# A change to a kernel

A Trainium2 kernel in raw Bass. Each change is traced through the code before it is run; then its result is given, and at the end why.

## The inputs

From the reference program:

~~~python
kernel_name = 'mk_macaron_d1_jaxref_r8_44e826'
~~~

The reference program's inputs, by name, type and shape:

~~~text
L0_attn_x: float32 [1, 2048, 128]
L0_attn_Wq: float32 [128, 128]
L0_attn_bq: float32 [128]
L0_attn_Wk: float32 [128, 128]
L0_attn_bk: float32 [128]
L0_attn_Wv: float32 [128, 128]
L0_attn_bv: float32 [128]
L0_attn_Wo: float32 [128, 128]
L0_attn_bo: float32 [128]
L0_ffn_ln1_w: float32 [128]
L0_ffn_ln2_w: float32 [128]
L0_ffn_wq: float32 [128, 128]
L0_ffn_wk: float32 [128, 64]
L0_ffn_wv: float32 [128, 64]
L0_ffn_wo: float32 [128, 128]
L0_ffn_router_w: float32 [128, 8]
L0_ffn_w_gate: float32 [8, 128, 448]
L0_ffn_w_up: float32 [8, 128, 448]
L0_ffn_w_down: float32 [8, 448, 128]
~~~

## The kernel

This version passes the check below. Parts that the changes do not touch are left out, as marked.

~~~python
import numpy as np
import concourse.bass as bass
from concourse import mybir
F32 = mybir.dt.float32
BF16 = mybir.dt.bfloat16
I32 = mybir.dt.int32
ALU = mybir.AluOpType
ACT = mybir.ActivationFunctionType
AX = mybir.AxisListType
T, D = 2048, 128
TT = T // 128
H, HD = 16, 8
HPG = 4
NG = H // HPG
CH = 512
NC = T // CH
TPC = CH // 128
KROWS = 96
GUARD = 9 * HD
E, M = 8, 448
MC, MR = 4, 112
NLAYER = 3
SCALE = float(1.0 / np.sqrt(np.float32(HD)))
MASKED = -1e30
ONES = float(np.array([0x3F803F80], np.uint32).view(np.float32)[0])
LN_EPS, RMS_EPS = 1e-5, 1e-6
W_Q, W_QR, W_K, W_KR, W_V = range(5)
V_LN1, V_BV, V_BO, V_LN2 = range(4)
TOPK = 2
NSLOT = (TOPK * T + E * 127) // 128
ROW = D + 2
SB, MB = 3, 3
BULK = 2 * NC
PB = 3
MD = 4
XR, OR = 8, 4
# ... lines 37 to 58 left out
        kind, j, at = late.pop(0)
# ... lines 60 to 140 left out
def macaron_kernel(nc, x_in, w5, b4, vecs, wo_w, rope, router, w_gate, w_up, w_down, out):
    def sb(name, shape, dt=F32):
        return nc.alloc_sbuf_tensor(name, shape, dt)
    xs = sb("xs", [128, TT, D])
    x1 = sb("x1", [128, TT, D])
    hT = sb("hT", [128, T])
# ... lines 147 to 150 left out
    rtab = probs[:, :, :, :].rearrange("p a h t -> p a (h t)")
    onat = sb("onat", [128, TT, D])
    arena = sb("arena", [128, 11 * CH])
    hn = onat
    def tmp(n):
        return arena[:, n * CH:(n + 1) * CH]
    otf = sb("otf", [128, 2, CH])
    rec = sb("rec", [128, 2, CH])
    w5s = otf[:, :, :].rearrange("p a t -> p (a t)")[:, 0:5 * D].rearrange("p (w d) -> p w d", w=5)
    b4s = sb("b4s", [128, 4])
    vbc = sb("vbc", [128, 4, D])
    wos = sb("wos", [128, D])
    rts = sb("rts", [128, E])
    wgs = sb("wgs", [128, E, M])
    wus = sb("wus", [128, E, M])
    wds = sb("wds", [128, E, MC, D])
    pay = arena[:, 0:TOPK * TT * ROW].rearrange("p (k t c) -> p k t c", k=TOPK, c=ROW)
# ... lines 168 to 177 left out
    before = sb("before", [128, E, E])
# ... lines 179 to 190 left out
    stats = sb("stats", [128, TT, 6])
    mv = sb("mv", [128, TT, 2])
    rst = sb("rst", [128, 4, TT])
# ... lines 194 to 200 left out
    ps = nc.alloc_psum_tensor("ps", [128, 8, CH], F32)
# ... lines 202 to 205 left out
    qsplit = nc.dram_tensor("qsplit", [3, 128, T], BF16, kind="Internal").ap()
    ksplit = nc.dram_tensor("ksplit", [5, 128, T], BF16, kind="Internal").ap()
    guard = nc.dram_tensor("guard", [MD, 3, 16, 128], BF16, kind="Internal").ap()
    sent = nc.dram_tensor("sent", [NSLOT * 128, ROW], F32, kind="Internal").ap()
    results = nc.dram_tensor("results", [TOPK * T, D], F32, kind="Internal").ap()
    weights_loaded = nc.alloc_semaphore("weights_loaded")
    sems = []
    def sem(name):
        s = nc.alloc_semaphore(name)
        sems.append(s)
        return s
    x_loaded = sem("x_loaded")
    const_ready = sem("const_ready")
    dve_s = sem("dve_s")
    pool_s = sem("pool_s")
    variance_ready = sem("variance_ready")
    roots_ready = sem("roots_ready")
    normed = sem("normed")
    tokens_turned = sem("tokens_turned")
    tokens_copied = sem("tokens_copied")
    projected = sem("projected")
    terms_ready = sem("terms_ready")
    rotated = sem("rotated")
# ... lines 229 to 235 left out
    params_loaded = sem("params_loaded")
    guard_zeroed = sem("guard_zeroed")
    output_zeroed = sem("output_zeroed")
    chunk_loaded = [sem(f"chunk_loaded{c}") for c in range(NC)]
# ... lines 240 to 250 left out
    output_copied = sem("output_copied")
    output_normalised = sem("output_normalised")
    dve_core_s = sem("dve_core_s")
    dve_router_s = sem("dve_router_s")
    residual_added = sem("residual_added")
    squares_ready = sem("squares_ready")
    root_ready = sem("root_ready")
    h2_ready = sem("h2_ready")
    h2_turned = sem("h2_turned")
    h2_copied = sem("h2_copied")
    logits_ready = sem("logits_ready")
    logits_shifted = sem("logits_shifted")
    logits_exp = sem("logits_exp")
# ... lines 264 to 288 left out
    def parts(i):
        return pbuf[i % PB].bitcast(BF16).rearrange("p (l t) -> p l t", l=3)
# ... lines 291 to 294 left out
    def load_operands(sp, g, cols, done):
        b, heads, rows = g % 2, slice(g * HPG, (g + 1) * HPG), 3 * HD
        for r in range(3):
            for src, at, dst in ((qsplit, 0, qa), (ksplit, r * HD, ka)):
                sp.dma_start(dst[r * rows:(r + 1) * rows, b, :, cols],
                             src.rearrange("l (i h) t -> (l i) h t", h=H)[at:at + rows, heads, cols]
                             ).then_inc(done, 16)
    def guard_rows(b):
        return qa[64:96, b, :, :].rearrange("p h t -> p (h t)").bitcast(F32)
    def key_guard(b):
        return ka[64:96, b, :, :].rearrange("p h t -> p (h t)").bitcast(F32)
    with nc.Block() as block:
        @block.sync
        def _(sp):
            sp.dma_start(xs[:, :, :], x_in.rearrange("(t p) d -> p t d", p=128)).then_inc(x_loaded, 16)
            sp.wait_ge(x_loaded, 16)
        @block.gpsimd
        def _(pool):
            pool.memset(key_guard(1), ONES).then_inc(pool_s, 1)
            pool.wait_ge(pool_s, 1)
            n = 1
            for tile, value in ((identf, 0.0), (identb, 0.0), (mask_rows, 0.0)):
                pool.memset(tile[:, :], value).then_inc(pool_s, 1)
                n += 1
            pool.iota(revi[:, :], pattern=[[-1, E]], base=E, channel_multiplier=0).then_inc(pool_s, 1)
            pool.iota(inti[:, 0:NSLOT], pattern=[[1, NSLOT]], base=0, channel_multiplier=0).then_inc(pool_s, 1)
            pool.iota(inti[:, NSLOT:], pattern=[[128, TT]], base=0, channel_multiplier=0).then_inc(pool_s, 1)
            pool.iota(rowid[:, :, :], pattern=[[T, TOPK], [128, TT]], base=0, channel_multiplier=1).then_inc(pool_s, 1)
            pool.memset(padrow[:, :], 0.0).then_inc(pool_s, 1)
            pool.memset(below[:, :], 0.0).then_inc(pool_s, 1)
            pool.memset(ones[:, :], 1.0).then_inc(pool_s, 1)
            pool.memset(before[:, :, :], 0.0).then_inc(pool_s, 1)
            pool.wait_ge(pool_s, n + 8)
            pool.iota(padrow[:, D + 1:D + 2].bitcast(I32), pattern=[[0, 1]], base=TOPK * T,
                      channel_multiplier=1).then_inc(const_ready, 1)
            pool.affine_select(out=below[:, :], in_=below[:, :], compare_op=ALU.is_ge, fill=1.0,
                               base=0, pattern=[[-1, 128]], channel_multiplier=1).then_inc(const_ready, 1)
            pool.affine_select(out=before[:, :, :], in_=before[:, :, :], compare_op=ALU.is_ge, fill=1.0,
                               base=0, pattern=[[-1, E], [1, E]], channel_multiplier=0).then_inc(const_ready, 1)
            pool.tensor_copy(jstep[:, :], inti[:, 0:NSLOT]).then_inc(const_ready, 1)
            pool.tensor_copy(kstep[:, :], inti[:, NSLOT:]).then_inc(const_ready, 1)
            for tile in (identf, identb):
                pool.affine_select(out=tile[:, :], in_=tile[:, :], compare_op=ALU.not_equal, fill=1.0,
                                   base=0, pattern=[[-1, 128]], channel_multiplier=1).then_inc(const_ready, 1)
            pool.affine_select(out=mask_rows[:, :], in_=mask_rows[:, :], compare_op=ALU.is_ge, fill=MASKED,
                               base=0, pattern=[[-1, 128]], channel_multiplier=1).then_inc(const_ready, 1)
            pool.tensor_copy(rev[:, :], revi[:, :]).then_inc(const_ready, 1)
            pool.wait_ge(const_ready, 9)
        @block.vector
        def _(dve):
            dve.memset(vv[:, :, :, :], 1.0).then_inc(dve_s, 1)
            dve.memset(key_guard(0), ONES).then_inc(dve_s, 1)
            dve.wait_ge(dve_s, 2)
    nc.all_engine_barrier(sems_to_clear=all_sems)
    with nc.Fori(0, NLAYER) as layer:
        with nc.Block() as block:
            @block.sync
            def _(sp):
                one = bass.ds(layer, 1)
                sp.dma_start(w5s[:, :, :], w5[one].rearrange("o p w d -> (o p) w d")).then_inc(params_loaded, 16)
                sp.dma_start(b4s[:, :], b4[one].rearrange("o p w -> (o p) w")).then_inc(params_loaded, 16)
                sp.dma_start(vbc[:, :, :].rearrange("p v d -> p (v d)"),
                             vecs[one].broadcast_to([128, 4 * D])).then_inc(params_loaded, 16)
                sp.dma_start(wos[:, :], wo_w[one].rearrange("o p d -> (o p) d")).then_inc(params_loaded, 16)
                sp.dma_start(rtab, rope[one].rearrange("o p a t -> (o p) a t")).then_inc(params_loaded, 16)
                def load_first(c):
                    for i in (2 * c, 2 * c + 1):
                        sp.wait_ge(parts_stored[i % PB], stored(i))
                    load_operands(sp, 0, slice(c * CH, (c + 1) * CH), chunk_loaded[c])
                sp.wait_ge(guard_zeroed, 2)
                for c in range(NC):
                    cols = slice(c * CH, (c + 1) * CH)
                    sp.wait_ge(part2_ready, 2 * c + 1)
                    sp.dma_start(qsplit[:, :, cols].rearrange("l p t -> p l t"), parts(2 * c)).then_inc(parts_stored[2 * c % PB], 16)
                    sp.wait_ge(part2_ready, 2 * c + 2)
                    sp.dma_start(ksplit[0:3, :, cols].rearrange("l p t -> p l t"),
                                 parts(2 * c + 1)).then_inc(parts_stored[(2 * c + 1) % PB], 16)
                    sp.dma_start(ksplit[3:5, :, cols].rearrange("l p t -> p l t"),
                                 parts(2 * c + 1)[:, 0:2, :]).then_inc(parts_stored[(2 * c + 1) % PB], 16)
                    if c:
                        load_first(c - 1)
                load_first(NC - 1)
                load_operands(sp, 1, slice(0, T), group_loaded[1])
                bulk = [(rts[:, :], router), (wgs[:, :, :], w_gate.rearrange("e d m -> d e m")),
                        (wus[:, :, :], w_up.rearrange("e d m -> d e m")),
                        (wds[0:MR, :, :, :], w_down.rearrange("e (c p) d -> p e c d", p=MR))]
                for ev in events:
                    if ev[0] == "maxout":
                        j = ev[1]
# ... lines 384 to 391 left out
                        if BULK <= j < BULK + len(bulk):
                            dst, src = bulk[j - BULK]
                            with sp.If(layer == 0):
                                sp.dma_start(dst, src).then_inc(weights_loaded, 16)
                        elif j == BULK + len(bulk):
                            sp.dma_start(sent.rearrange("(j p) c -> p j c", p=128),
                                         padrow[:, :].rearrange("p (o c) -> p o c", o=1).broadcast_to([128, NSLOT, ROW])
                                         ).then_inc(sent_reset, 16)
                    elif ev[0] == "reload" and ev[1] + 2 < NG:
                        sp.wait_ge(guard_zeroed, ev[1] + 3)
                        load_operands(sp, ev[1] + 2, slice(0, T), group_loaded[ev[1] + 2])
                sp.wait_ge(sent_reset, 16)
            @block.vector
            def _(dve):
                n = [0]
                def link(ins):
                    n[0] += 1
                    ins.then_inc(dve_s, 1)
                    dve.wait_ge(dve_s, n[0])
                for t in range(TT):
                    ins = dve.bn_stats(stats[:, t, :], xs[:, t, :])
                link(ins)
                for t in range(TT):
                    ins = dve.bn_aggr(mv[:, t, :], stats[:, t, :])
                link(ins)
                dve.tensor_scalar(rst[:, 0, :], mv[:, :, 1], LN_EPS, None, ALU.add).then_inc(variance_ready, 1)
                dve.wait_ge(roots_ready, 1)
                link(dve.reciprocal(rst[:, 0, :], rst[:, 0, :]))
                for t in range(TT):
                    ins = dve.tensor_scalar(x1[:, t, :], xs[:, t, :], mv[:, t, 0:1], rst[:, 0, t:t + 1],
                                            ALU.subtract, ALU.mult)
                link(ins)
                for t in range(TT):
                    ins = dve.tensor_tensor_reduce(hn[:, t, :], x1[:, t, :], x1[:, t, :], 1.0, 0.0,
                                                   ALU.mult, ALU.add, rst[:, 1, t:t + 1])
                link(ins)
                dve.tensor_scalar(rst[:, 1, :], rst[:, 1, :], 1.0 / D, RMS_EPS, ALU.mult, ALU.add).then_inc(variance_ready, 1)
                dve.wait_ge(roots_ready, 2)
                link(dve.reciprocal(rst[:, 1, :], rst[:, 1, :]))
                with dve.If(layer == 1):
                    dve.memset(rst[:, 3, :], 1.0).then_inc(dve_s, 1)
                with dve.If(layer != 1):
                    dve.tensor_copy(rst[:, 3, :], rst[:, 1, :]).then_inc(dve_s, 1)
                n[0] += 1
                dve.wait_ge(dve_s, n[0])
                dve.wait_ge(params_loaded, 80)
                def norms(c):
                    for t in range(TPC * c, TPC * (c + 1)):
                        ins = dve.tensor_scalar(x1[:, t, :], xs[:, t, :], mv[:, t, 0:1], rst[:, 0, t:t + 1],
                                                ALU.subtract, ALU.mult)
                    link(ins)
                    for t in range(TPC * c, TPC * (c + 1)):
                        dve.scalar_tensor_tensor(hn[:, t, :], x1[:, t, :], rst[:, 3, t:t + 1], vbc[:, V_LN1, :],
                                                 ALU.mult, ALU.mult).then_inc(normed, 1)
                norms(0)
                norms(1)
                def remainder(i):
                    dve.wait_ge(part0_ready, i + 1)
                    dve.tensor_tensor(tmp(6 + i % 2), tmp(4 + i % 2), parts(i)[:, 0, :], ALU.subtract).then_inc(remainder_ready, 1)
                for c in range(NC):
                    cols = slice(c * CH, (c + 1) * CH)
                    for which in (0, 1):
                        i = 2 * c + which
                        if i >= 2:
                            dve.wait_ge(rotated, i - 1)
                        for k in (0, 1):
                            dve.wait_ge(projected, 2 * i + k + 1)
                            dve.scalar_tensor_tensor(tmp(2 * (i % 2) + k), ps[:, 2 + 2 * which + k, :],
                                                     b4s[:, 2 * which + k:2 * which + k + 1], rtab[:, k, cols],
                                                     ALU.add, ALU.mult).then_inc(terms_ready, 1)
                        if i:
                            if i >= 3:
# ... lines 464 to 468 left out
                    dve.tensor_tensor(vv[:, TPC * c:TPC * (c + 1), :, 0:HD],
                                      ps[:, 6 + c % 2, :].rearrange("p (t h d) -> p t h d", t=TPC, h=H),
                                      vbc[:, V_BV:V_BV + 1, :].rearrange("p o (h d) -> p o h d", h=H).broadcast_to(
                                          [128, TPC, H, HD]), ALU.add).then_inc(values_ready, 1)
                dve.wait_ge(part2_ready, 2 * NC - 2)
                remainder(2 * NC - 1)
                dve.wait_ge(rotated, 2 * NC)
                dve.wait_ge(values_ready, NC)
                dve.memset(ps[:, 6:8, :], 0.0).then_inc(output_zeroed, 1)
                mi = 0
                n = [0]
                def link(ins):
                    n[0] += 1
                    ins.then_inc(dve_core_s, 1)
                    dve.wait_ge(dve_core_s, n[0])
                for ev in events:
# ... lines 485 to 502 left out
                    elif kind == "maxout":
# ... lines 504 to 507 left out
                        link(dve.tensor_copy(m3[:, j % MD, 0, :], src))
                        dve.tensor_tensor(mr, src, m3[:, j % MD, 0, :], ALU.subtract).then_inc(filler_used, 1)
                        dve.wait_ge(filler_used, mi)
                        link(dve.tensor_copy(m3[:, j % MD, 1, :], mr))
                        dve.tensor_tensor(m3[:, j % MD, 2, :], mr, m3[:, j % MD, 1, :],
                                          ALU.subtract).then_inc(guard_split, 1)
                    elif kind == "normalise":
                        j = ev[1]
# ... lines 516 to 518 left out
                        dve.tensor_tensor(
                            onat[:, TPC * c:TPC * (c + 1), 32 * g:32 * g + 32].rearrange("p q (h i) -> p q h i", i=HD),
                            turned[:, :, :, 0:HD], rden[:, :, :, :].broadcast_to([128, TPC, HPG, HD]),
                            ALU.mult).then_inc(filler_used, 1)
                        dve.wait_ge(filler_used, mi)
                        dve.engine_nop().then_inc(output_normalised, 1)
                    elif kind == "turn":
                        c = ev[1]
                        dve.tensor_copy(hT[:, c * CH:(c + 1) * CH], ps[:, bank, :]).then_inc(filler_used, 1)
                    elif kind == "project":
                        c = ev[1]
                        rows = slice(TPC * c, TPC * (c + 1))
                        y = rec[:, 0, :].rearrange("p (t d) -> p t d", d=D)
                        dve.tensor_tensor(y, ps[:, bank, :].rearrange("p (t d) -> p t d", d=D),
                                          vbc[:, V_BO:V_BO + 1, :].broadcast_to([128, TPC, D]),
                                          ALU.add).then_inc(filler_used, 1)
                        dve.wait_ge(filler_used, mi)
                        with dve.If(layer == 1):
                            dve.tensor_tensor(xs[:, rows, :], xs[:, rows, :], y, ALU.add).then_inc(residual_added, 1)
                        with dve.If(layer != 1):
                            dve.tensor_tensor(x1[:, rows, :], x1[:, rows, :], y, ALU.add).then_inc(residual_added, 1)
                        dve.wait_ge(residual_added, c + 1)
                        for k in range(TPC):
                            t = TPC * c + k
                            ins = dve.tensor_tensor_reduce(rec[:, 1, k * D:(k + 1) * D], x1[:, t, :], x1[:, t, :],
                                                           1.0, 0.0, ALU.mult, ALU.add, rst[:, 2, t:t + 1])
                        link(ins)
            @block.gpsimd
            def _(pool):
                for b in (0, 1):
                    pool.memset(guard_rows(b), 0.0).then_inc(guard_zeroed, 1)
                pool.wait_ge(guard_zeroed, 2)
                def third(i):
                    pool.wait_ge(part1_ready, i + 1)
                    pool.tensor_tensor(parts(i)[:, 2, :], tmp(6 + i % 2), parts(i)[:, 1, :],
                                       ALU.subtract).then_inc(part2_ready, 1)
                for i in range(2 * NC):
                    pool.wait_ge(terms_ready, 2 * i + 2)
                    if i >= 2:
                        pool.wait_ge(remainder_ready, i - 1)
                    pool.tensor_tensor(tmp(4 + i % 2), tmp(2 * (i % 2)), tmp(2 * (i % 2) + 1),
                                       ALU.add).then_inc(rotated, 1)
                    if i:
                        third(i - 1)
                third(2 * NC - 1)
                pool.wait_ge(part2_ready, 2 * NC)
                for ev in events:
                    if ev[0] == "scores":
                        _, s, j, kt, h = ev
                        if kt >= TPC * chunks[j][1] and h == HPG - 1:
                            pool.wait_ge(probs_ready, HPG * (s + 1))
                            own = probs[:, s % 2, :, 0:128]
                            pool.affine_select(out=own, in_=own, compare_op=ALU.is_ge, fill=0.0, base=0,
                                               pattern=[[0, HPG], [1, 128]], channel_multiplier=-1
                                               ).then_inc(masked, 1)
                    elif ev[0] == "reload" and ev[1] + 2 < NG:
                        pool.wait_ge(scores_ready, group_end(ev[1]))
                        pool.wait_ge(masked, TPC * NC * (ev[1] + 1) + TPC)
                        pool.memset(guard_rows(ev[1] % 2), 0.0).then_inc(guard_zeroed, 1)
                        pool.wait_ge(guard_zeroed, ev[1] + 3)
            @block.scalar
            def _(act):
                act.wait_ge(variance_ready, 1)
                act.activation(rst[:, 0, :], rst[:, 0, :], ACT.Sqrt).then_inc(roots_ready, 1)
                act.wait_ge(variance_ready, 2)
                act.activation(rst[:, 1, :], rst[:, 1, :], ACT.Sqrt).then_inc(roots_ready, 1)
                def second(i):
                    act.wait_ge(remainder_ready, i + 1)
                    act.activation(parts(i)[:, 1, :], tmp(6 + i % 2), ACT.Copy).then_inc(part1_ready, 1)
                def turned(c):
                    act.wait_ge(tokens_turned, c + 1)
                    act.activation(hT[:, c * CH:(c + 1) * CH], ps[:, c % 2, :], ACT.Copy).then_inc(tokens_copied, 1)
                turned(0)
                for c in range(NC):
                    if c + 1 < NC:
                        turned(c + 1)
                    for i in (2 * c, 2 * c + 1):
                        act.wait_ge(rotated, i + 1)
                        if i >= PB:
                            act.wait_ge(parts_stored[i % PB], stored(i - PB))
                        act.activation(parts(i)[:, 0, :], tmp(4 + i % 2), ACT.Copy).then_inc(part0_ready, 1)
                        if i:
                            second(i - 1)
                second(2 * NC - 1)
                for ev in events:
                    if ev[0] == "scores":
                        _, s, j, kt, h = ev
                        g, c = chunks[j]
                        n = CH - max(0, kt - TPC * c) * 128
                        u = HPG * s + h
                        if s >= 2 and h == 0:
                            act.wait_ge(values_weighted, s - 1)
                        act.wait_ge(scores_ready, u + 1)
                        act.activation(probs[:, s % 2, h, 0:n], ps[:, u % SB, 0:n], ACT.Exp,
                                       scale=SCALE).then_inc(probs_ready, 1)
                    elif ev[0] == "evacuate":
                        j = ev[1]
                        act.wait_ge(values_weighted, sum(TPC * (c + 1) for _, c in chunks[:j + 1]))
                        if j >= 2:
                            act.wait_ge(output_normalised, j - 1)
                        act.activation(otf[:, j % 2, :], ps[:, 6 + j % 2, :], ACT.Copy).then_inc(output_copied, 1)
            @block.tensor
            def _(pe):
                def turn_tokens(c):
                    for k in range(TPC):
                        t = TPC * c + k
                        pe.wait_ge(normed, t + 1)
                        if c >= 2:
                            pe.wait_ge(tokens_copied, c - 1)
                        ins = pe.transpose(ps[:, c % 2, k * 128:(k + 1) * 128], hn[:, t, :], identf[:, :])
                    ins.then_inc(tokens_turned, 1)
                turn_tokens(0)
                for c in range(NC):
                    if c + 1 < NC:
                        turn_tokens(c + 1)
                    pe.wait_ge(tokens_copied, c + 1)
                    pe.wait_ge(params_loaded, 80)
                    for w in range(4):
                        if c:
                            pe.wait_ge(terms_ready, 4 * (c - 1) + w + 1)
                        pe.matmul(ps[:, 2 + w, :], w5s[:, w, :], hT[:, c * CH:(c + 1) * CH],
                                  start=True, stop=True).then_inc(projected, 1)
                    if c >= 2:
# ... lines 642 to 646 left out
                    ins.then_inc(values_projected, 1)
                pe.wait_ge(terms_ready, 4 * NC)
                pe.wait_ge(values_ready, NC)
                mi = 0
                pe.wait_ge(output_zeroed, 1)
                for ev in events:
# ... lines 653 to 658 left out
                    if kind == "rowmax":
# ... lines 660 to 662 left out
                        if qt == 0 and h0 == 0 and (kc == 0 or c == 0):
                            pe.wait_ge(group_loaded[g] if g else chunk_loaded[c], 16 * 6)
                        tile = TPC * c + qt
                        n = min(CH, (tile + 1) * 128 - kc * CH)
# ... lines 667 to 731 left out
        with nc.Block() as block:
            @block.tensor
            def _(pe):
                with pe.If(layer != 1):
                    for c in range(NC):
                        if c >= 2:
                            pe.wait_ge(h2_copied, c - 1)
                        for k in range(TPC):
                            t = TPC * c + k
                            pe.wait_ge(h2_ready, t + 1)
                            ins = pe.transpose(ps[:, 4 + c % 2, k * 128:(k + 1) * 128], pay[:, 0, t, 0:D], identf[:, :])
                        ins.then_inc(h2_turned, 1)
                    pe.wait_ge(weights_loaded, 64)
                    for t in range(TT):
                        pe.wait_ge(h2_copied, t // TPC + 1)
                        ins = pe.matmul(ps[:, 6, t * E:(t + 1) * E], hT[:, t * 128:(t + 1) * 128], rts[:, :],
                                        start=True, stop=True)
                    ins.then_inc(logits_ready, 1)
                    pe.wait_ge(taken_ready, 1)
                    taken = gw[:, 5, :, :].rearrange("p t e -> p (t e)")
                    pe.matmul(ps[:, 7, 0:TT * E], below[:, :], taken, start=True, stop=True)
                    pe.matmul(ps[:, 7, TT * E:2 * TT * E], ones[:, :], taken, start=True, stop=True).then_inc(ranks_ready, 1)
            @block.scalar
            def _(act):
                with act.If(layer != 1):
                    act.wait_ge(squares_ready, 1)
                    act.activation(rst[:, 2, :], rst[:, 2, :], ACT.Sqrt).then_inc(root_ready, 1)
                    for c in range(NC):
                        act.wait_ge(h2_turned, c + 1)
                        act.activation(hT[:, c * CH:(c + 1) * CH], ps[:, 4 + c % 2, :], ACT.Copy).then_inc(h2_copied, 1)
                    act.wait_ge(logits_shifted, 1)
                    act.activation(gw[:, 0, :, :], gw[:, 0, :, :], ACT.Exp).then_inc(logits_exp, 1)
            @block.vector
            def _(dve):
                with dve.If(layer != 1):
                    n = [0]
                    def link(ins):
                        n[0] += 1
                        ins.then_inc(dve_router_s, 1)
                        dve.wait_ge(dve_router_s, n[0])
                    dve.tensor_scalar(rst[:, 2, :], rst[:, 2, :], 1.0 / D, RMS_EPS, ALU.mult, ALU.add).then_inc(squares_ready, 1)
                    dve.wait_ge(root_ready, 1)
                    link(dve.reciprocal(rst[:, 3, :], rst[:, 2, :]))
                    for t in range(TT):
                        dve.scalar_tensor_tensor(pay[:, 0, t, 0:D], x1[:, t, :], rst[:, 3, t:t + 1], vbc[:, V_LN2, :],
                                                 ALU.mult, ALU.mult).then_inc(h2_ready, 1)
                    dve.wait_ge(logits_ready, 1)
                    lg = ps[:, 6, 0:TT * E].rearrange("p (t e) -> p t e", e=E)
# ... lines 780 to 783 left out
                    link(dve.tensor_reduce(gs[:, 0, :], lg, axis=AX.X, op=ALU.max))
                    dve.tensor_tensor(gw[:, 0, :, :], lg, wide(0), ALU.subtract).then_inc(logits_shifted, 1)
                    dve.wait_ge(logits_exp, 1)
                    link(dve.tensor_reduce(gs[:, 1, :], gw[:, 0, :, :], axis=AX.X, op=ALU.add))
# ... lines 788 to 797 left out
                    pick(gw[:, 3, :, :], gw[:, 4, :, :], 4, 3)
                    dve.tensor_tensor(gw[:, 5, :, :], gw[:, 2, :, :], gw[:, 4, :, :], ALU.add).then_inc(taken_ready, 1)
                    link(dve.tensor_tensor(gs[:, 5, :], gs[:, 2, :], gs[:, 4, :], ALU.add))
                    link(dve.reciprocal(gs[:, 0, :], gs[:, 5, :]))
# ... lines 802 to 840 left out
            def _(pool):
                with pool.If(layer != 1):
                    pool.wait_ge(h2_ready, TT)
                    for k in range(TOPK):
                        pool.tensor_copy(pay[:, k, :, D + 1].bitcast(I32), rowid[:, k, :])
                    pool.tensor_copy(pay[:, 1, :, 0:D], pay[:, 0, :, 0:D])
        with nc.Block() as block:
            @block.gpsimd
            def _(pool):
                with pool.If(layer != 1):
                    for k in range(TOPK):
                        for t in range(TT):
                            pool.indirect_dma_start(sent, bass.IndirectOffsetOnAxis(ap=posi[:, k, t:t + 1], axis=0),
                                                    pay[:, k, t, :], None).then_inc(rows_sent, 16)
                    for u in range(NSLOT):
                        pool.wait_ge(out_copied, u + 1)
                        pool.indirect_dma_start(
                            results,
                            bass.IndirectOffsetOnAxis(ap=xring[:, u % XR, D + 1:D + 2].bitcast(I32), axis=0),
                            obuf[:, u % OR, :], None, bounds_check=TOPK * T - 1,
                            oob_is_err=False).then_inc(results_stored[u % OR], 16)
                    pool.wait_ge(rows_sent, 16 * TOPK * TT)
                    for k in range(OR):
                        pool.wait_ge(results_stored[k], 16 * len(range(k, NSLOT, OR)))
                    pool.dma_reset(swdge_sems)
            @block.sync
            def _(sp):
                with sp.If(layer != 1):
                    sp.wait_ge(rows_sent, 16 * TOPK * TT)
                    for u in range(NSLOT):
                        if u >= XR:
                            v = u - XR
                            sp.wait_ge(results_stored[v % OR], 16 * (v // OR + 1))
                        sp.dma_start(xring[:, u % XR, :], sent[u * 128:(u + 1) * 128, :]).then_inc(tile_loaded[u % XR], 16)
                    for k in range(OR):
                        sp.wait_ge(results_stored[k], 16 * len(range(k, NSLOT, OR)))
                    for c in range(NC):
                        for k in range(TOPK):
                            rows = slice(k * T + c * CH, k * T + (c + 1) * CH)
                            sp.dma_start(arena[:, rows].rearrange("p (t d) -> p t d", d=D),
                                         results[rows, :].rearrange("(t p) d -> p t d", p=128)
                                         ).then_inc(results_loaded[c], 16)
# ... lines 883 to 925 left out
            def _(act):
                def copy_turned(u):
                    act.wait_ge(tile_turned, u + 1)
                    if u >= 2:
                        act.wait_ge(gate_up_ready, 2 * (u - 1))
                    act.activation(xt[:, u % 2, :], ps[:, 7, 0:128], ACT.Copy).then_inc(tile_copied, 1)
                with act.If(layer != 1):
                    copy_turned(0)
                    for i in range(NSLOT + 1):
                        if i + 1 < NSLOT:
                            copy_turned(i + 1)
                        if i < NSLOT:
                            act.wait_ge(gate_up_ready, 2 * i + 1)
                            if i >= 2:
                                act.wait_ge(act_ready, i - 1)
                            act.activation(sgb[i % 2], ps[:, 2 * (i % 2), 0:M], ACT.Silu).then_inc(silu_ready, 1)
                        if i:
                            u = i - 1
                            act.wait_ge(act_turned, u + 1)
                            if u >= 2:
                                act.wait_ge(down_ready, u - 1)
                            act.activation(atb[u % 2], ps[0:MR, 4 + u % 2, :].rearrange("p (c t) -> p c t", c=MC),
                                           ACT.Copy).then_inc(act_copied, 1)
            @block.vector
            def _(dve):
                with dve.If(layer != 1):
                    for i in range(NSLOT + 2):
                        if i < NSLOT:
                            dve.wait_ge(tile_loaded[i % XR], 16 * (i // XR + 1))
                            dve.wait_ge(silu_ready, i + 1)
                            dve.wait_ge(gate_up_ready, 2 * i + 2)
                            if i >= 2:
                                dve.wait_ge(act_turned, i - 1)
                            dve.scalar_tensor_tensor(acb[i % 2], sgb[i % 2], xring[:, i % XR, D:D + 1],
                                                     ps[:, 2 * (i % 2) + 1, 0:M], ALU.mult, ALU.mult).then_inc(act_ready, 1)
                        if i >= 2:
                            u = i - 2
                            dve.wait_ge(down_ready, u + 1)
                            if u >= OR:
                                dve.wait_ge(results_stored[u % OR], 16 * (u // OR))
                            dve.tensor_copy(obuf[:, u % OR, :], ps[:, 6, 0:D]).then_inc(out_copied, 1)
                    n = 0
                    for c in range(NC):
                        dve.wait_ge(results_loaded[c], 16 * TOPK)
                        x1c = x1[:, TPC * c:TPC * (c + 1), :].rearrange("p t d -> p (t d)")
                        xsc = xs[:, TPC * c:TPC * (c + 1), :].rearrange("p t d -> p (t d)")
                        for k in range(TOPK):
                            dve.tensor_tensor(x1c, x1c, arena[:, k * T + c * CH:k * T + (c + 1) * CH],
                                              ALU.add).then_inc(sum_ready, 1)
                            n += 1
                            dve.wait_ge(sum_ready, n)
                        dve.scalar_tensor_tensor(xsc, x1c, 0.5, xsc, ALU.mult, ALU.add)
        nc.all_engine_barrier(sems_to_clear=all_sems)
    with nc.Block() as block:
        @block.sync
        def _(sp):
            sp.dma_start(out.rearrange("(t p) d -> p t d", p=128), xs[:, :, :]).then_inc(x_loaded, 16)
            sp.wait_ge(x_loaded, 16)
def rotary_tables():
    i = np.arange(HD // 2, dtype=np.float32)
# ... lines 986 to 996 left out
def kernel(**inputs):
# ... lines 998 to 1007 left out
    ffn5 = np.stack([fq, fq[:, other_half], fk, fk[:, other_half], fv], 1)
    aq, ak, av = v[a + "Wq"].T, v[a + "Wk"].T, v[a + "Wv"].T
    att5 = np.stack([aq, aq, ak, ak, av], 1)
    zero, one = np.zeros(D, np.float32), np.ones(D, np.float32)
    b_ffn = np.stack([zero] * 4, 1)
    b_att = np.stack([v[a + "bq"], v[a + "bq"], v[a + "bk"], v[a + "bk"]], 1)
    v_ffn = np.concatenate([v[f + "ln1_w"], zero, zero, v[f + "ln2_w"]])
    v_att = np.concatenate([one, v[a + "bv"], v[a + "bo"], one])
    wo_f, wo_a = v[f + "wo"], v[a + "Wo"].T
    by_dim = np.arange(H * HD).reshape(H, HD).T.reshape(-1)
    def turned(w):
        return np.concatenate([w[:, :4][:, :, by_dim], w[:, 4:]], 1)
    ffn5, att5, b_att = turned(ffn5), turned(att5), b_att[by_dim]
    arrays = {
        "x_in": v[a + "x"].reshape(T, D),
        "w5": np.stack([ffn5, att5, ffn5]),
        "b4": np.stack([b_ffn, b_att, b_ffn]),
        "vecs": np.stack([v_ffn, v_att, v_ffn]),
        "wo_w": np.stack([wo_f, wo_a, wo_f]),
        "rope": rotary_tables(),
        "router": v[f + "router_w"],
        "w_gate": v[f + "w_gate"],
        "w_up": v[f + "w_up"],
# ... lines 1031 to 1034 left out
    args = [nc.dram_tensor(k, b.shape, mybir.dt.from_np(b.dtype), kind="ExternalInput").ap() for k, b in arrays.items()]
    out = nc.dram_tensor("out", (T, D), F32, kind="ExternalOutput").ap()
# ... lines 1037 to 1040 left out
~~~

## The check

Each version is built for the chip and then run in the instruction-level simulator with its race detector on. The run must end, and the outputs must be finite and agree with the reference within bounds. A version can fail by a data race, a semaphore race, a deadlock, NaN or inf, wrong values, a read of memory that it has not written, or a refusal by the build. The simulator fills memory that was never written with NaN and refuses most reads of bytes that still belong to an earlier tile.

## Change 1, to the kernel above

~~~diff
--- before.py
+++ after.py
@@ -25,7 +25,8 @@
 ONES = float(np.array([0x3F803F80], np.uint32).view(np.float32)[0])
 LN_EPS, RMS_EPS = 1e-5, 1e-6
 W_Q, W_QR, W_K, W_KR, W_V = range(5)
-V_LN1, V_BV, V_BO, V_LN2 = range(4)
+V_BV, V_BO, V_LN2 = range(3)
+C_LN1, C_MUL, C_ADD = 4, 5, 6
 TOPK = 2
 NSLOT = (TOPK * T + E * 127) // 128
 ROW = D + 2
@@ -157,8 +158,8 @@
     otf = sb("otf", [128, 2, CH])
     rec = sb("rec", [128, 2, CH])
     w5s = otf[:, :, :].rearrange("p a t -> p (a t)")[:, 0:5 * D].rearrange("p (w d) -> p w d", w=5)
-    b4s = sb("b4s", [128, 4])
-    vbc = sb("vbc", [128, 4, D])
+    b4s = sb("b4s", [128, 7])
+    vbc = sb("vbc", [128, 3, D])
     wos = sb("wos", [128, D])
     rts = sb("rts", [128, E])
     wgs = sb("wgs", [128, E, M])
@@ -219,6 +220,9 @@
     dve_s = sem("dve_s")
     pool_s = sem("pool_s")
     variance_ready = sem("variance_ready")
+    table_loaded = [sem(f"table_loaded{c}") for c in range(NC)]
+    x1_ready = sem("x1_ready")
+    stats_ready = sem("stats_ready")
     roots_ready = sem("roots_ready")
     normed = sem("normed")
     tokens_turned = sem("tokens_turned")
@@ -254,6 +258,7 @@
     dve_router_s = sem("dve_router_s")
     residual_added = sem("residual_added")
     squares_ready = sem("squares_ready")
+    squares_done = sem("squares_done")
     root_ready = sem("root_ready")
     h2_ready = sem("h2_ready")
     h2_turned = sem("h2_turned")
@@ -306,8 +311,10 @@
     with nc.Block() as block:
         @block.sync
         def _(sp):
-            sp.dma_start(xs[:, :, :], x_in.rearrange("(t p) d -> p t d", p=128)).then_inc(x_loaded, 16)
-            sp.wait_ge(x_loaded, 16)
+            for c in range(NC):
+                rows = slice(TPC * c, TPC * (c + 1))
+                sp.dma_start(xs[:, rows, :], x_in[c * CH:(c + 1) * CH, :].rearrange("(t p) d -> p t d", p=128)
+                             ).then_inc(chunk_loaded[c], 16)
         @block.gpsimd
         def _(pool):
             pool.memset(key_guard(1), ONES).then_inc(pool_s, 1)
@@ -340,28 +347,35 @@
                                base=0, pattern=[[-1, 128]], channel_multiplier=1).then_inc(const_ready, 1)
             pool.tensor_copy(rev[:, :], revi[:, :]).then_inc(const_ready, 1)
             pool.wait_ge(const_ready, 9)
+            pool.memset(guard_rows(0), 0.0).then_inc(guard_zeroed, 1)
+            pool.wait_ge(guard_zeroed, 1)
         @block.vector
         def _(dve):
             dve.memset(vv[:, :, :, :], 1.0).then_inc(dve_s, 1)
             dve.memset(key_guard(0), ONES).then_inc(dve_s, 1)
-            dve.wait_ge(dve_s, 2)
+            for c in range(NC):
+                dve.wait_ge(chunk_loaded[c], 16)
+                for t in range(TPC * c, TPC * (c + 1)):
+                    dve.bn_stats(stats[:, t, :], xs[:, t, :]).then_inc(stats_ready, 1)
+                dve.wait_ge(stats_ready, TPC * (c + 1))
+                for t in range(TPC * c, TPC * (c + 1)):
+                    dve.bn_aggr(mv[:, t, :], stats[:, t, :]).then_inc(dve_s, 1)
+            dve.wait_ge(dve_s, 2 + TT)
     nc.all_engine_barrier(sems_to_clear=all_sems)
     with nc.Fori(0, NLAYER) as layer:
         with nc.Block() as block:
             @block.sync
             def _(sp):
                 one = bass.ds(layer, 1)
+                sp.dma_start(b4s[:, :], b4[one].rearrange("o p w -> (o p) w")).then_inc(params_loaded, 16)
                 sp.dma_start(w5s[:, :, :], w5[one].rearrange("o p w d -> (o p) w d")).then_inc(params_loaded, 16)
-                sp.dma_start(b4s[:, :], b4[one].rearrange("o p w -> (o p) w")).then_inc(params_loaded, 16)
                 sp.dma_start(vbc[:, :, :].rearrange("p v d -> p (v d)"),
-                             vecs[one].broadcast_to([128, 4 * D])).then_inc(params_loaded, 16)
+                             vecs[one].broadcast_to([128, 3 * D])).then_inc(params_loaded, 16)
                 sp.dma_start(wos[:, :], wo_w[one].rearrange("o p d -> (o p) d")).then_inc(params_loaded, 16)
-                sp.dma_start(rtab, rope[one].rearrange("o p a t -> (o p) a t")).then_inc(params_loaded, 16)
                 def load_first(c):
                     for i in (2 * c, 2 * c + 1):
                         sp.wait_ge(parts_stored[i % PB], stored(i))
                     load_operands(sp, 0, slice(c * CH, (c + 1) * CH), chunk_loaded[c])
-                sp.wait_ge(guard_zeroed, 2)
                 for c in range(NC):
                     cols = slice(c * CH, (c + 1) * CH)
                     sp.wait_ge(part2_ready, 2 * c + 1)
@@ -374,6 +388,7 @@
                     if c:
                         load_first(c - 1)
                 load_first(NC - 1)
+                sp.wait_ge(guard_zeroed, 1)
                 load_operands(sp, 1, slice(0, T), group_loaded[1])
                 bulk = [(rts[:, :], router), (wgs[:, :, :], w_gate.rearrange("e d m -> d e m")),
                         (wus[:, :, :], w_up.rearrange("e d m -> d e m")),
@@ -398,7 +413,7 @@
                                          padrow[:, :].rearrange("p (o c) -> p o c", o=1).broadcast_to([128, NSLOT, ROW])
                                          ).then_inc(sent_reset, 16)
                     elif ev[0] == "reload" and ev[1] + 2 < NG:
-                        sp.wait_ge(guard_zeroed, ev[1] + 3)
+                        sp.wait_ge(guard_zeroed, ev[1] + 2)
                         load_operands(sp, ev[1] + 2, slice(0, T), group_loaded[ev[1] + 2])
                 sp.wait_ge(sent_reset, 16)
             @block.vector
@@ -408,41 +423,16 @@
                     n[0] += 1
                     ins.then_inc(dve_s, 1)
                     dve.wait_ge(dve_s, n[0])
-                for t in range(TT):
-                    ins = dve.bn_stats(stats[:, t, :], xs[:, t, :])
-                link(ins)
-                for t in range(TT):
-                    ins = dve.bn_aggr(mv[:, t, :], stats[:, t, :])
-                link(ins)
-                dve.tensor_scalar(rst[:, 0, :], mv[:, :, 1], LN_EPS, None, ALU.add).then_inc(variance_ready, 1)
+                dve.wait_ge(params_loaded, 16 * 4)
+                dve.tensor_scalar(rst[:, 0, :], mv[:, :, 1], LN_EPS, None, ALU.add)
+                dve.tensor_scalar(rst[:, 1, :], mv[:, :, 1], b4s[:, C_MUL:C_MUL + 1], b4s[:, C_ADD:C_ADD + 1],
+                                  ALU.mult, ALU.add).then_inc(variance_ready, 1)
                 dve.wait_ge(roots_ready, 1)
-                link(dve.reciprocal(rst[:, 0, :], rst[:, 0, :]))
-                for t in range(TT):
-                    ins = dve.tensor_scalar(x1[:, t, :], xs[:, t, :], mv[:, t, 0:1], rst[:, 0, t:t + 1],
-                                            ALU.subtract, ALU.mult)
-                link(ins)
-                for t in range(TT):
-                    ins = dve.tensor_tensor_reduce(hn[:, t, :], x1[:, t, :], x1[:, t, :], 1.0, 0.0,
-                                                   ALU.mult, ALU.add, rst[:, 1, t:t + 1])
-                link(ins)
-                dve.tensor_scalar(rst[:, 1, :], rst[:, 1, :], 1.0 / D, RMS_EPS, ALU.mult, ALU.add).then_inc(variance_ready, 1)
-                dve.wait_ge(roots_ready, 2)
-                link(dve.reciprocal(rst[:, 1, :], rst[:, 1, :]))
-                with dve.If(layer == 1):
-                    dve.memset(rst[:, 3, :], 1.0).then_inc(dve_s, 1)
-                with dve.If(layer != 1):
-                    dve.tensor_copy(rst[:, 3, :], rst[:, 1, :]).then_inc(dve_s, 1)
-                n[0] += 1
-                dve.wait_ge(dve_s, n[0])
-                dve.wait_ge(params_loaded, 80)
+                link(dve.reciprocal(rst[:, 0:2, :], rst[:, 2:4, :]))
                 def norms(c):
                     for t in range(TPC * c, TPC * (c + 1)):
-                        ins = dve.tensor_scalar(x1[:, t, :], xs[:, t, :], mv[:, t, 0:1], rst[:, 0, t:t + 1],
-                                                ALU.subtract, ALU.mult)
-                    link(ins)
-                    for t in range(TPC * c, TPC * (c + 1)):
-                        dve.scalar_tensor_tensor(hn[:, t, :], x1[:, t, :], rst[:, 3, t:t + 1], vbc[:, V_LN1, :],
-                                                 ALU.mult, ALU.mult).then_inc(normed, 1)
+                        dve.tensor_scalar(hn[:, t, :], xs[:, t, :], mv[:, t, 0:1], rst[:, 1, t:t + 1],
+                                          ALU.subtract, ALU.mult).then_inc(normed, 1)
                 norms(0)
                 norms(1)
                 def remainder(i):
@@ -454,6 +444,8 @@
                         i = 2 * c + which
                         if i >= 2:
                             dve.wait_ge(rotated, i - 1)
+                        if which == 0:
+                            dve.wait_ge(table_loaded[c], 16)
                         for k in (0, 1):
                             dve.wait_ge(projected, 2 * i + k + 1)
                             dve.scalar_tensor_tensor(tmp(2 * (i % 2) + k), ps[:, 2 + 2 * which + k, :],
@@ -533,21 +525,29 @@
                                           vbc[:, V_BO:V_BO + 1, :].broadcast_to([128, TPC, D]),
                                           ALU.add).then_inc(filler_used, 1)
                         dve.wait_ge(filler_used, mi)
+                        if c == 0:
+                            dve.wait_ge(x1_ready, TT)
                         with dve.If(layer == 1):
                             dve.tensor_tensor(xs[:, rows, :], xs[:, rows, :], y, ALU.add).then_inc(residual_added, 1)
+                            dve.wait_ge(residual_added, c + 1)
+                            for t in range(TPC * c, TPC * (c + 1)):
+                                dve.bn_stats(stats[:, t, :], xs[:, t, :]).then_inc(stats_ready, 1)
+                            dve.wait_ge(stats_ready, TPC * (c + 1))
+                            for t in range(TPC * c, TPC * (c + 1)):
+                                dve.bn_aggr(mv[:, t, :], stats[:, t, :]).then_inc(squares_done, 1)
                         with dve.If(layer != 1):
                             dve.tensor_tensor(x1[:, rows, :], x1[:, rows, :], y, ALU.add).then_inc(residual_added, 1)
-                        dve.wait_ge(residual_added, c + 1)
-                        for k in range(TPC):
-                            t = TPC * c + k
-                            ins = dve.tensor_tensor_reduce(rec[:, 1, k * D:(k + 1) * D], x1[:, t, :], x1[:, t, :],
-                                                           1.0, 0.0, ALU.mult, ALU.add, rst[:, 2, t:t + 1])
-                        link(ins)
+                            dve.wait_ge(residual_added, c + 1)
+                            for k in range(TPC):
+                                t = TPC * c + k
+                                dve.tensor_tensor_reduce(rec[:, 1, k * D:(k + 1) * D], x1[:, t, :], x1[:, t, :],
+                                                         1.0, 0.0, ALU.mult, ALU.add, rst[:, 2, t:t + 1]
+                                                         ).then_inc(squares_done, 1)
+                        dve.wait_ge(squares_done, TPC * (c + 1))
             @block.gpsimd
             def _(pool):
-                for b in (0, 1):
-                    pool.memset(guard_rows(b), 0.0).then_inc(guard_zeroed, 1)
-                pool.wait_ge(guard_zeroed, 2)
+                pool.memset(guard_rows(1), 0.0).then_inc(guard_zeroed, 1)
+                pool.wait_ge(guard_zeroed, 1)
                 def third(i):
                     pool.wait_ge(part1_ready, i + 1)
                     pool.tensor_tensor(parts(i)[:, 2, :], tmp(6 + i % 2), parts(i)[:, 1, :],
@@ -562,6 +562,10 @@
                         third(i - 1)
                 third(2 * NC - 1)
                 pool.wait_ge(part2_ready, 2 * NC)
+                pool.wait_ge(roots_ready, 1)
+                for t in range(TT):
+                    pool.tensor_scalar(x1[:, t, :], xs[:, t, :], mv[:, t, 0:1], rst[:, 0, t:t + 1],
+                                       ALU.subtract, ALU.mult).then_inc(x1_ready, 1)
                 for ev in events:
                     if ev[0] == "scores":
                         _, s, j, kt, h = ev
@@ -571,23 +575,26 @@
                             pool.affine_select(out=own, in_=own, compare_op=ALU.is_ge, fill=0.0, base=0,
                                                pattern=[[0, HPG], [1, 128]], channel_multiplier=-1
                                                ).then_inc(masked, 1)
-                    elif ev[0] == "reload" and ev[1] + 2 < NG:
+                    elif ev[0] == "reload" and ev[1] + 2 <= NG:
                         pool.wait_ge(scores_ready, group_end(ev[1]))
                         pool.wait_ge(masked, TPC * NC * (ev[1] + 1) + TPC)
                         pool.memset(guard_rows(ev[1] % 2), 0.0).then_inc(guard_zeroed, 1)
-                        pool.wait_ge(guard_zeroed, ev[1] + 3)
+                        pool.wait_ge(guard_zeroed, ev[1] + 2)
             @block.scalar
             def _(act):
+                for c in range(NC):
+                    act.dma_start(rtab[:, :, c * CH:(c + 1) * CH],
+                                  rope[bass.ds(layer, 1)].rearrange("o p a t -> (o p) a t")[:, :, c * CH:(c + 1) * CH]
+                                  ).then_inc(table_loaded[c], 16)
                 act.wait_ge(variance_ready, 1)
-                act.activation(rst[:, 0, :], rst[:, 0, :], ACT.Sqrt).then_inc(roots_ready, 1)
-                act.wait_ge(variance_ready, 2)
-                act.activation(rst[:, 1, :], rst[:, 1, :], ACT.Sqrt).then_inc(roots_ready, 1)
+                act.activation(rst[:, 2:4, :], rst[:, 0:2, :], ACT.Sqrt).then_inc(roots_ready, 1)
                 def second(i):
                     act.wait_ge(remainder_ready, i + 1)
                     act.activation(parts(i)[:, 1, :], tmp(6 + i % 2), ACT.Copy).then_inc(part1_ready, 1)
                 def turned(c):
                     act.wait_ge(tokens_turned, c + 1)
-                    act.activation(hT[:, c * CH:(c + 1) * CH], ps[:, c % 2, :], ACT.Copy).then_inc(tokens_copied, 1)
+                    act.activation(hT[:, c * CH:(c + 1) * CH], ps[:, c % 2, :], ACT.Copy,
+                                   scale=b4s[:, C_LN1:C_LN1 + 1]).then_inc(tokens_copied, 1)
                 turned(0)
                 for c in range(NC):
                     if c + 1 < NC:
@@ -632,7 +639,7 @@
                     if c + 1 < NC:
                         turn_tokens(c + 1)
                     pe.wait_ge(tokens_copied, c + 1)
-                    pe.wait_ge(params_loaded, 80)
+                    pe.wait_ge(params_loaded, 64)
                     for w in range(4):
                         if c:
                             pe.wait_ge(terms_ready, 4 * (c - 1) + w + 1)
@@ -974,7 +981,14 @@
                                               ALU.add).then_inc(sum_ready, 1)
                             n += 1
                             dve.wait_ge(sum_ready, n)
-                        dve.scalar_tensor_tensor(xsc, x1c, 0.5, xsc, ALU.mult, ALU.add)
+                        dve.scalar_tensor_tensor(xsc, x1c, 0.5, xsc, ALU.mult, ALU.add).then_inc(residual_added, 1)
+                        dve.wait_ge(residual_added, NC + c + 1)
+                        for t in range(TPC * c, TPC * (c + 1)):
+                            dve.bn_stats(stats[:, t, :], xs[:, t, :]).then_inc(stats_ready, 1)
+                        dve.wait_ge(stats_ready, TPC * (c + 1))
+                        for t in range(TPC * c, TPC * (c + 1)):
+                            dve.bn_aggr(mv[:, t, :], stats[:, t, :]).then_inc(squares_done, 1)
+                    dve.wait_ge(squares_done, 2 * TT)
         nc.all_engine_barrier(sems_to_clear=all_sems)
     with nc.Block() as block:
         @block.sync
@@ -1011,8 +1025,10 @@
     zero, one = np.zeros(D, np.float32), np.ones(D, np.float32)
     b_ffn = np.stack([zero] * 4, 1)
     b_att = np.stack([v[a + "bq"], v[a + "bq"], v[a + "bk"], v[a + "bk"]], 1)
-    v_ffn = np.concatenate([v[f + "ln1_w"], zero, zero, v[f + "ln2_w"]])
-    v_att = np.concatenate([one, v[a + "bv"], v[a + "bo"], one])
+    c_ffn = np.stack([v[f + "ln1_w"], one * np.float32(1.0 + RMS_EPS), one * np.float32(RMS_EPS * LN_EPS)], 1)
+    c_att = np.stack([one, one, one * np.float32(LN_EPS)], 1)
+    v_ffn = np.concatenate([zero, zero, v[f + "ln2_w"]])
+    v_att = np.concatenate([v[a + "bv"], v[a + "bo"], one])
     wo_f, wo_a = v[f + "wo"], v[a + "Wo"].T
     by_dim = np.arange(H * HD).reshape(H, HD).T.reshape(-1)
     def turned(w):
@@ -1021,7 +1037,7 @@
     arrays = {
         "x_in": v[a + "x"].reshape(T, D),
         "w5": np.stack([ffn5, att5, ffn5]),
-        "b4": np.stack([b_ffn, b_att, b_ffn]),
+        "b4": np.stack([np.concatenate(p, 1) for p in ((b_ffn, c_ffn), (b_att, c_att), (b_ffn, c_ffn))]),
         "vecs": np.stack([v_ffn, v_att, v_ffn]),
         "wo_w": np.stack([wo_f, wo_a, wo_f]),
         "rope": rotary_tables(),
~~~

### Trace

1. Hunks in order.
 - Constants: `V_LN1` dropped, `V_BV, V_BO, V_LN2` = 0, 1, 2; `C_LN1, C_MUL, C_ADD` = 4, 5, 6.
 - `b4s` becomes [128, 7], `vbc` becomes [128, 3, D].
 - New semaphores: `table_loaded[0..3]`, `x1_ready`, `stats_ready`, `squares_done`.
 - Prologue: x arrives in four DMAs on `chunk_loaded[c]`; Pool zeroes `guard_rows(0)`; DVE computes `stats` and `mv`.
 - SP in the layer: `b4s` first, no rope DMA, four parameter DMAs; the guard wait moves before group 1; the reload wait is `ev[1] + 2`.
 - DVE in the layer: both variances up front, one reciprocal, a one-step `norms`, table waits; "project" also makes next-layer statistics.
 - Pool: zeroes `guard_rows(1)` only, writes `x1`, handles reloads up to `<= NG`.
 - ACT: issues the rope DMAs into `rtab`, one Sqrt, `turned` with a scale. PE: `params_loaded` 64.
 - MoE tail: statistics after the residual. Host: new columns in `b4`, shorter `vecs`.

2. Prologue loads. `chunk_loaded[c]` gets 16 and DVE waits for 16 on each before `bn_stats`. SP no longer waits; can an increment land after the barrier's clear? DVE has seen all four full counts before it reaches the barrier, so none is outstanding. `x_loaded` is first used by the final store, 0 to 16. `load_operands` later adds 6 × 16 per chunk, and PE waits for `16 * 6`; starting from zero, this fits.

3. Prologue statistics. `stats_ready` is 4, 8, 12, 16 at the waits `TPC * (c + 1)`. `dve_s` takes 2 memsets and 16 `bn_aggr`, and the wait is `2 + TT` = 18. All `mv` has landed before layer 0.

4. Parameter counts. Four SP DMAs add 64; DVE and PE wait for 64. DVE waits before reading `b4s[:, C_MUL:C_MUL + 1]`. ACT reads `b4s[:, C_LN1...]` without its own wait, but it has waited for `variance_ready`, which DVE raises after its params wait. Closed through that chain.

5. Formula. For the FFN layers the old product is 1/sqrt(var+e) times 1/sqrt(var/(var+e)+r), which equals 1/sqrt(var(1+r)+re). `c_ffn` holds 1+RMS_EPS and RMS_EPS*LN_EPS. For attention the old second factor was 1 and `c_att` holds 1 and LN_EPS. Both agree.

6. Scale by `ln1_w`. It was applied along the free dimension of `hn`; now it multiplies `hT`, whose partition is the feature. Should it be permuted by `by_dim`? `turned` permutes output columns of the first four matrices, not their input rows, and `b_att[by_dim]` is a separate array from `c_att`. Feature order is therefore natural. The Trainium skill's ScalarE page allows scale as a [128,1] pointer operand.

7. `rst` traffic. DVE writes rows 0 and 1; the increment sits on the second instruction, and the passing loops also signal only through the last of a run on this queue, which the skill's PSUM page calls strict FIFO. ACT reads rows 0:2, writes 2:4, and raises `roots_ready` to 1. DVE then reads 2:4 and overwrites 0:2. `link` takes `dve_s` from 0 to 1 and waits for it, so the norms read finished values. The `link` inside `norms` goes together with its own counter step, so no count is left over.

8. Pool writes `x1` after `pool.wait_ge(roots_ready, 1)`. That is ACT's root, not DVE's reciprocal: can Pool read `rst[:, 0, t:t + 1]` too early? Pool has already passed `terms_ready` 2 at i=0, up to 16 at i=7. DVE raises those only after the linked reciprocal. The read is ordered. `xs` and `mv` are stable: in layer 0 from the prologue, later across the layer barrier. The operands are SBUF fp32, none in PSUM.

9. Consumers of `x1`. The first "project" waits `x1_ready` 16 before altering `xs` (layer 1) or `x1` (others). The existing wait `residual_added, c + 1` demands chunk order 0..3, so c=0 comes first. `mv` is rewritten in layer 1 only after this same wait. Pool reaches its 16 instructions before any event wait, so no cycle forms: its masks merely come later.

10. Project counts. Layer 1, c=0: `residual_added` 1, `stats_ready` 4, `squares_done` 4; c=3 gives 4, 16, 16. Other layers: `squares_done` 4 to 16 through the reduces, `stats_ready` 0. Only one branch executes. The common wait `TPC * (c + 1)` is met in both, and it replaces the removed `link`, so `rec` and `rst[:, 2]` are finished.

11. MoE tail. `residual_added` goes from 4 to 5..8, matching `NC + c + 1`. `stats_ready` goes 4..16 from 0. `squares_done` goes 16 to 32 = `2 * TT`. The visible clear happens only at the layer end. `mv` for the next layer comes from the updated `xs`; for layer 2 it comes from layer 1's project branch.

12. Rope table. ACT writes `rtab` columns per chunk; DVE waits `table_loaded[c]` at `which == 0` before both q and k terms. `rtab` is a view of `probs`: could an Exp overwrite it early? Exp follows `scores_ready`, and PE starts events only after `terms_ready, 4 * NC`, by which time every table has been waited for and read. The previous layer's `probs` use is behind the barrier.

13. Guard rows. Pool makes `guard_zeroed` 1 for buffer 1; SP waits 1 before group 1. Reload 0 zeroes buffer 0, count 2, and SP waits 2; reload 1 gives 3, and SP waits 3. Reload 2 zeroes buffer 0, count 4, serving the next layer. Its wait is `masked` 52 of 64 total, after `group_end(2)`; group 3 uses buffer 1. Layer 0 has the prologue's memset, completed before the barrier, so rows 64 to 71 are loaded after it. `core_schedule` is left out: that it emits reload 2, behind 52 masks, is unseen, though the `ev[1] + 2 < NG` filter only makes sense if later reloads exist. Whether an MoE view overlays `qa` is also left out.

14. `vbc`. The new indices match `v_ffn` = zero, zero, ln2 and `v_att` = bv, bo, one; the DMA width 3*D matches. SBUF shrinks by 512 - 12 bytes per partition.

15. Weighing. No printed line yields a fault. The riskiest new access is Pool's read of `rst[:, 0]`, closed by `pool.wait_ge(terms_ready, 2 * i + 2)`. The remaining doubt is the persistence of zeroed `guard_rows(0)` over the MoE phase and the unseen reload event, which would show as wrong values. The forecast is a pass.

Verdict before the run: it passes the check (chance of passing: 84 in 100).

### Result

The version passed the check. It also gave the right result on a Trainium2 chip.

## Why change 1 passed

A near version failed with a data race:

~~~text
RaceCondition: Serialization hazard (Pool instruction with Q7 core 0 writing SBUF partitions 64-79 then Pool instruction with Q7 core 4 writing SBUF partitions 64-79): the earlier instruction is Pool instruction #28 and engine Pool is only synchronized with Pool instructions through #27 when the current instruction issues; two Q7 cores both reading, or both writing, the same 16 SBUF partitions at the same time can corrupt data and hang the Pool engine (seen on trn2 hardware). Make the Pool engine wait for the earlier instruction's completion before it issues the current one.
Earlier instruction:
[cut]
~~~

From that version to this one:

~~~diff
--- before.py
+++ after.py
@@ -548,4 +548,5 @@
             def _(pool):
                 pool.memset(guard_rows(1), 0.0).then_inc(guard_zeroed, 1)
+                pool.wait_ge(guard_zeroed, 1)
                 def third(i):
                     pool.wait_ge(part1_ready, i + 1)
~~~

The version is most easily broken at the first Pool instructions of the layer. `pool.memset(guard_rows(1), 0.0)` works on `qa[64:96, ...]`. Counted from its start partition, Q7 core 0 writes partitions 64-79. The next Pool compute instruction is the full-height `pool.tensor_tensor(tmp(4 + i % 2), ...)`, where core 4 writes those same partitions. The near version had only `pool.wait_ge(terms_ready, 2 * i + 2)` between them. That waits for the DVE's terms and says nothing about the memset. The message reports this kind of pair: core 0 then core 4 on partitions 64-79, the earlier one being Pool instruction #28 and Pool synchronised only through #27. It does not name the two code lines, but the only line added between the failing and the passing version is the wait on this memset, so the earlier instruction is the memset and the later one is the first rotation, the next Pool compute instruction.

`pool.wait_ge(guard_zeroed, 1)` holds the second instruction until the memset completes. The rule comes from the message; the GPSIMD page adds that consecutive Pool instructions are no barrier between cores. The kernel before the change had `pool.wait_ge(guard_zeroed, 2)` after both memsets. The other changes of partition start are covered as well. `pool.wait_ge(const_ready, 9)` stands before the memset of `guard_rows(0)` and `pool.wait_ge(guard_zeroed, 1)` after it. The `masked` wait precedes each reload memset, and `pool.wait_ge(guard_zeroed, ev[1] + 2)` follows it.

The trace in hindsight. The forecast was right. Steps 7, 8 and 10 closed the real data risks of roots, `x1` and branch counts, but no step asked whether the Pool memset at partition 64 had completed before the next Pool instruction. Step 13 counted `guard_zeroed` only for SP and the reloads, and step 15 put the greatest risk in Pool's read of `rst[:, 0]`. Recounted: `guard_zeroed` goes 1, 2, 3, 4 if reload 2 is emitted, and `masked` is awaited at 52 there. That reload event rests on the left-out `core_schedule`, and whether an MoE view overlays `qa` was also unseen. The correct result in the simulator and on the chip settles both doubts for the test's inputs.

To carry over. When a change removes or merges Pool memsets on operands that start at another partition than the neighbouring Pool instructions, check that on each side a wait, an explicit drain or a barrier makes Pool wait for the earlier instruction's completion; a wait on another engine's unrelated semaphore does not do this.
